# A change to a kernel

A Trainium2 kernel in raw Bass. Each change is traced through the code before it is run; then its result is given, and at the end why.

## The inputs

From the reference program:

~~~python
kernel_name = 'mk_gnn_preln_d2_gnn_r16_19786e'
_drawn_inputs = setup_inputs
def setup_inputs(seed: int=0):
    np.random.seed(seed)
    _w = jnp.asarray
    def _rec_inputs():
        import jax
        import jax.numpy as jnp
        _gk = jax.random.key(seed)
        x = -0.0001978 + 0.9998 * jax.random.normal(jax.random.fold_in(_gk, 1), (6250, 128), jnp.float32)
        _s = jax.random.randint(jax.random.fold_in(_gk, 2), (100000,), 0, 6250, jnp.int32)
        _d = jax.random.randint(jax.random.fold_in(_gk, 3), (100000,), 0, 6250, jnp.int32)
        _loop = jnp.arange(6250, dtype=jnp.int32)
        src = jnp.concatenate([_s, _d, _loop])
        dst = jnp.concatenate([_d, _s, _loop])
        _o = jnp.argsort(dst, stable=True)
        src = src[_o]
        dst = dst[_o]
        return (x, src, dst)
    x, src, dst = _rec_inputs()
    def _L0_gnn_setup():
        import jax, jax.numpy as jnp
        import numpy as np
        N_NODES = 3125
        N_EDGES = 50000
        D_MODEL = 128
        N_HEAD = 8
        key = jax.random.key(seed)
        k_e, k_x, k_q, k_k, k_v = jax.random.split(key, 5)
        bound = float(np.sqrt(6.0 / (D_MODEL + D_MODEL)))
        return {'edge_index': jax.random.randint(k_e, (2, N_EDGES), 0, N_NODES, dtype=jnp.int64), 'embeds': jax.random.normal(k_x, (N_NODES, D_MODEL), dtype=jnp.float32), 'Wq': jax.random.uniform(k_q, (D_MODEL, D_MODEL), jnp.float32, -bound, bound), 'Wk': jax.random.uniform(k_k, (D_MODEL, D_MODEL), jnp.float32, -bound, bound), 'Wv': jax.random.uniform(k_v, (D_MODEL, D_MODEL), jnp.float32, -bound, bound), 'gamma': jnp.ones((D_MODEL,), jnp.float32), 'beta': jnp.zeros((D_MODEL,), jnp.float32), 'n_head': N_HEAD}
    _L0_gnn_all = _L0_gnn_setup()
    _L0_gnn_in = {k: v for k, v in _L0_gnn_all.items() if k in ('Wq', 'Wk', 'Wv', 'gamma', 'beta')}
    del _L0_gnn_all
    def _L1_gnn_setup():
        import jax, jax.numpy as jnp
        import numpy as np
        N_NODES = 2500
        N_EDGES = 40000
        D_FEAT = 128
        key = jax.random.key(seed)
        k1, k2, k3, k4 = jax.random.split(key, 4)
        x = jax.random.normal(k1, (N_NODES, D_FEAT), dtype=jnp.float32)
        beta = jax.random.uniform(k2, (1,), dtype=jnp.float32)
        row = jax.random.randint(k3, (N_EDGES,), 0, N_NODES)
        col = (row + 1 + jax.random.randint(k4, (N_EDGES,), 0, N_NODES - 1)) % N_NODES
        edge_index = jnp.stack([row, col]).astype(jnp.int64)
        return {'x': x, 'beta': beta, 'edge_index': edge_index}
    _L1_gnn_all = _L1_gnn_setup()
    _L1_gnn_in = {k: v for k, v in _L1_gnn_all.items() if k in ('beta',)}
    del _L1_gnn_all
    return {'x': x, 'src': src, 'dst': dst, 'L0_gnn_Wq': _L0_gnn_in['Wq'], 'L0_gnn_Wk': _L0_gnn_in['Wk'], 'L0_gnn_Wv': _L0_gnn_in['Wv'], 'L0_gnn_gamma': _L0_gnn_in['gamma'], 'L0_gnn_beta': _L0_gnn_in['beta'], 'L1_gnn_beta': _L1_gnn_in['beta']}
def setup_inputs(seed=0):
    import zlib
    import numpy as np
    out = dict(_drawn_inputs(seed))
    spreads = {'L0_gnn_gamma': (1.0, 0.2), 'L0_gnn_beta': (0.0, 0.1)}
    factors = {}
    for name, (base, spread) in spreads.items():
        noise = np.random.default_rng([zlib.crc32(name.encode()), seed]).standard_normal(out[name].shape)
        drawn = base * np.exp(spread * noise) if base else spread * noise
        out[name] = jnp.asarray(drawn.astype(out[name].dtype))
    for name, factor in factors.items():
        out[name] = (out[name] * factor).astype(out[name].dtype)
    return out
~~~

## The kernel

This version passes the check below. Parts that the changes do not touch are left out, as marked.

~~~python
import concourse.bass as bass
from concourse import mybir
from contextlib import ExitStack
P = 128
N = 6250
D = 128
HEADS = 8
HD = D // HEADS
E = 206250
NBLK = (N + P - 1) // P
NPAD = NBLK * P
NBUK = NBLK + 1
TAIL = N - (NBLK - 1) * P
LASTB = NBLK - 1
STEP = 10
CHUNK = 90
SPC = CHUNK // STEP
SIGN_AT, STAGE_AT, ROWS_AT, ADDR_AT, HOT_AT, ROWI_AT = 1, 2, 5, 7, 3, 8
# ... lines 19 to 24 stand in the diff
CSTORE = 3
NCHUNK = 18
COLS = NCHUNK * CHUNK
LASTROW = E - (P - 1) * COLS
PAD_SRC = P * NBLK
BATCH = 10
BATCHES = CHUNK // BATCH
BRING = 3
GT = 4
GE = GT * P
ROW = 16
OWN = 1 << (P * CHUNK + NBUK * (ROW - 1) + ROW * P - 1).bit_length()
CG = (P * CHUNK + NBUK * (ROW - 1) + ROW * P - 1) // (ROW * P)
UPG = 4
UW = GE // UPG
UNITS = (E + NBLK * (ROW - 1 + UW - 1)) // UW
GROUPS = -(-UNITS // UPG)
# ... lines 42 to 45 left out
ROOM = CG * P * ROW
KEY, MARK, SRC_BIT = 16, 128, 1 << 30
KEYS, LOCS = (1 << 13) - 1, (1 << 8) - 1
RING0 = 8
RING1 = 12
NEAR = 4
SLABS = -(-NT // P)
WHOLE = NT // P
REST = NT - WHOLE * P
LOADS = ((0, 4), (4, 8), (8, SLABS))
FILL_STEP = (N - SLABS * P) // (P - 1)
SOON = 4
IDS0, IDS1 = 4, 4
TRIO = 3
FOUR = 4
QUADS = -(-GROUPS // FOUR)
# ... lines 62 to 67 left out
PART = 7
PARTS = NBLK // PART
EARLY = 4
AW0 = D + HEADS
AW1 = D + 1
TW = D + 2
# ... lines 74 to 76 left out
i32 = mybir.dt.int32
ALU = mybir.AluOpType
ACT = mybir.ActivationFunctionType
AX_X = mybir.AxisListType.X
ds = bass.ds
def need(eng, semaphore, value):
    if isinstance(value, int) and value <= 0:
        return
    eng.wait_ge(semaphore, value)
# ... lines 86 to 94 left out
def under(ap, n):
    return ap.unsqueeze(1).broadcast_to((ap.shape[0], n, ap.shape[1]))
def sort_and_project(nc, mem, dram, ins):
    src, dst, x, wq, wk, wv, gamma, beta, cos_beta = ins
    with ExitStack() as ctx:
        def sb(name, shape, dt=f32):
            return ctx.enter_context(nc.sbuf_tensor(name, shape, dt))
        def sem(name):
            return ctx.enter_context(nc.semaphore(name))
        iota, ident, x_sb, q_sb, s_go = mem["iota"], mem["ident"], mem["x"], mem["q"], mem["go"]
        h_sb = mem["h"][:, 0:NBLK * D].rearrange("p (t f) -> p t f", f=D)
        slots, loc_f, blkid, gb_sb, cb_sb = mem["slots"], mem["loc"], mem["blkid"], mem["gb"], mem["cb"]
        PS = mem["psum"]
# ... lines 108 to 111 left out
        blk_b = sb("blk_b", [P, COLS], bf16)
        pk_f = sb("pk_f", [P, COLS])
        tri = sb("tri", [P, P])
        tri_b = sb("tri_b", [P, P], bf16)
        rest_b = sb("rest_b", [P, P], bf16)
        less_b = sb("less_b", [P, P], bf16)
        bidiag = sb("bidiag", [P, P])
        ones_b = sb("ones_b", [P, 1], bf16)
        ones_2 = sb("ones_2", [2, P], bf16)
# ... lines 121 to 124 left out
        stat = sb("stat", [P, 4, NBLK])
        row_no = mem["slot_words"][:, 0:CG * P].bitcast(f32)
        hot_words = mem["acc"][:, 0:3 * NBUK * CHUNK // 2].bitcast(bf16)
        hot = hot_words[:, 0:2 * NBUK * CHUNK].rearrange("p (r b c) -> p r b c", r=2, c=CHUNK)
        bucket_no = hot_words[:, 2 * NBUK * CHUNK:3 * NBUK * CHUNK].rearrange("p (b c) -> p b c", c=CHUNK)
# ... lines 130 to 143 left out
        cnt_row = part_room[0:1, :].rearrange("p (r k n) -> p r k n", r=2, k=CSTORE)
        to_part = part_room.bitcast(bf16)[:, 0:BRING * P * BATCH].rearrange("p (k n c) -> p k n c", k=BRING, c=BATCH)
        cnt = sb("cnt", [NBUK, NCHUNK * STEP])
        off = sb("off", [NBUK, NCHUNK * STEP])
        off_i = sb("off_i", [NBUK, 2, NCHUNK * STEP], i32)
        off_parts = sb("off_parts", [NBUK, 2, NCHUNK * STEP], bf16)
        offrow = sb("offrow", [2, 2, NBUK * STEP], bf16)
        addr = sb("addr", [P, 2, CG], i32)
        stage = sb("stage", [P, 2, CG * ROW])
        bk = sb("bk", [NBUK, 4])
        bk_i = sb("bk_i", [NBUK, 2], i32)
        n_i = sb("n_i", [NBUK, 2, NCHUNK], i32)
        edges = sb("edges", [NBUK, NCHUNK])
        rows = sb("rows", [NBUK, NCHUNK])
        before = sb("before", [NBUK, NCHUNK])
        first = sb("first", [NBUK, NCHUNK])
        edge = sb("edge", [NBUK, NCHUNK])
        delta = sb("delta", [NBUK, NCHUNK])
        step_d = sb("step_d", [NBUK, NCHUNK])
        step_i = sb("step_i", [NBUK, 2, NCHUNK], i32)
        step_b = sb("step_b", [NBUK, NCHUNK, 3], bf16)
        row_f = sb("row_f", [P, CG])
        gid = sb("gid", [1, UPG, GROUPS])
        h_now = sb("h_now", [P, 2, QT, D])
        hT = sb("hT", [P, QT * P])
        kv = sb("kv", [P, 2, QT, 2 * D])
        cnt_ps = [PS[0:1, 512 * k:512 * k + NBUK * STEP] for k in range(4)]
# ... lines 171 to 177 stand in the diff
        hT_ps = PS[:, 2048:2048 + QT * P]
        qkv_ps = [PS[:, 2560 + 512 * k:2560 + 512 * k + 3 * D] for k in range(QT)]
        qkv_all = PS[:, 2560:2560 + 512 * QT].rearrange("p (k f) -> p k f", f=512)
        s_const = sem("s_const")
        s_pool = sem("s_pool")
        s_pads = sem("s_pads")
        s_src, s_dst, s_x, s_w, s_gb = (sem(n) for n in ("s_src", "s_dst", "s_x", "s_w", "s_gb"))
        s_filler = sem("s_filler")
        s_filled = sem("s_filled")
        s_prep = sem("s_prep")
        s_hot = sem("s_hot")
# ... lines 189 to 195 stand in the diff
        s_pknow = sem("s_pknow")
        s_equal = sem("s_equal")
        s_gcount = sem("s_gcount")
        s_base = sem("s_base")
# ... lines 200 to 203 left out
        s_gid = sem("s_gid")
        s_gidread = sem("s_gidread")
        s_offc = sem("s_offc")
        s_offd = sem("s_offd")
        s_row = [sem("s_row0"), sem("s_row1")]
        s_rank = sem("s_rank")
        s_ranked = sem("s_ranked")
# ... lines 211 to 219 left out
        s_scat = [sem("s_scat0"), sem("s_scat1")]
        s_mean = sem("s_mean")
        s_sq = sem("s_sq")
        s_var = sem("s_var")
        s_std = sem("s_std")
        s_scale = sem("s_scale")
# ... lines 226 to 254 left out
        def load_ends(eng, tile, edges, done):
            for a, b in ((0, 96), (96, 112), (112, P - 1)):
                if a == 96:
                    eng.wait_ge(s_pads, 2)
                eng.dma_start(tile[a:b, :], edges[a * COLS:b * COLS].rearrange("(p c) -> p c", c=COLS)).then_inc(done, 16)
            eng.dma_start(tile[P - 1:P, 0:LASTROW],
                          edges[(P - 1) * COLS:E].rearrange("(p c) -> p c", p=1)).then_inc(done, 16)
        @block.sync
        def _(sp):
            load_ends(sp, src_i, src, s_src)
            sp.wait_ge(s_filler, 2)
            sp.dma_start(words_in(dram, 0, WHOLE), filler[:, 0:WHOLE, :]).then_inc(s_filled, 16)
            sp.dma_start(last_words(dram), filler[0:REST, WHOLE, :]).then_inc(s_filled, 16)
            for k, w in enumerate((wq, wk, wv)):
                sp.dma_start(w_sb[:, k * D:(k + 1) * D], w).then_inc(s_w, 16)
            for k, w in enumerate((gamma, beta)):
                sp.dma_start(gb_sb[:, k, :], w.rearrange("(o f) -> o f", o=1).broadcast_to((P, D))).then_inc(s_gb, 16)
# ... lines 272 to 290 stand in the diff
                    if tiles:
                        s, first_tile, n = tiles
                        sp.wait_ge(s_hnow, s + 1)
                        sp.dma_start(h_sb[:, ds(first_tile, n), :], h_now[:, half, 0:n, :]).then_inc(s_hd[half], 16)
# ... lines 295 to 301 left out
            def loads(t, r):
                if not (isinstance(t, int) and t == NCHUNK // 2 - 1):
                    sp.wait_ge(s_rank, SPC * (2 * t + r) + 1)
                    sp.dma_start(offrow[:, r:r + 1, :], dram["offs"][:, ds(2 * t + r + 2, 1), :]).then_inc(s_row[r], 16)
# ... lines 306 to 310 left out
            sp.wait_ge(s_gb, 48)
            sp.wait_ge(s_filled, 32)
        @block.gpsimd
        def _(pool):
# ... lines 315 to 349 left out
            def scatters(t, r, part):
# ... lines 351 to 356 left out
                for g in range(per * part, per * (part + 1)):
                    pool.indirect_dma_start(
                        out=words_of, out_offset=bass.IndirectOffsetOnAxis(ap=addr[:, r, g:g + 1], axis=0),
                        in_=stage[:, r, g * ROW:(g + 1) * ROW], in_offset=None).then_inc(s_scat[r], 16)
            def chunk(t, r):
                ch = 2 * t + r
                for n, b in enumerate(POOLED_AT):
# ... lines 364 to 366 left out
                    nc.gpsimd.tensor_tensor(to_place[:, k, :, :].rearrange("p c n -> p n c"), is_place[:, k, :, :],
                                            under(pk_now[:, r, BATCH * b:BATCH * (b + 1)], CG * ROW),
                                            ALU.mult).then_inc(s_pooled, 1)
                    if b in SCATTER_AT and r == 1:
                        scatters(t, 0, SCATTER_AT.index(b))
                    elif b in SCATTER_AT and not (isinstance(t, int) and t == 0):
                        scatters(t - 1, 1, SCATTER_AT.index(b))
            every_chunk(pool, chunk)
            for part in range(len(SCATTER_AT)):
                scatters(NCHUNK // 2 - 1, 1, part)
            for r in range(2):
# ... lines 378 to 385 stand in the diff
                need(pe, s_cntrow, ch - 3)
                for m in range(SPC):
# ... lines 388 to 396 stand in the diff
            pe.wait_ge(s_stepb, 1)
            for k in range(UPG):
# ... lines 399 to 418 stand in the diff
                pe.wait_ge(s_stepb, 1)
                need(pe, s_rowsread, ch)
                for g in range(CG):
                    last = nc.tensor.matmul(row_ps[:, 3 * g:3 * g + 3], start[0:NBUK, g * P:(g + 1) * P],
                                            step_b[:, ds(ch, 1), :].rearrange("p o k -> p (o k)"),
                                            start=True, stop=True)
                last.then_inc(s_rows, 1)
            def project(tiles, half, turn):
                s, first_tile, n = tiles
                if turn:
                    pe.wait_ge(s_gidread, 1)
# ... lines 430 to 434 left out
                else:
                    pe.wait_ge(s_hTc, s + 1)
                    pe.wait_ge(s_gidread, 1)
# ... lines 438 to 442 left out
            def chunk(t, r):
                ch, following, next_but_one = 2 * t + r, after(t, r, 1), after(t, r, 2)
                need(pe, s_stage, ch - 1)
                for b in range(BATCHES):
# ... lines 447 to 456 left out
                    if b in POOLED_AT:
                        pe.wait_ge(s_pooled, len(POOLED_AT) * ch + POOLED_AT.index(b) + 1)
# ... lines 459 to 461 left out
                        last = nc.tensor.matmul(place_ps[r], to_part[:, k, :, c], pieces[:, k, c, :],
                                                start=(b == 0 and c == 0), stop=(b == BATCHES - 1 and c == BATCH - 1))
# ... lines 464 to 470 stand in the diff
                rank(0, 1, m)
            pe.wait_ge(s_w, 48)
            every_chunk(pe, chunk)
# ... lines 474 to 479 stand in the diff
            act.dma_start(x_sb[0:TAIL, LASTB, :], x[LASTB * P:N, :]).then_inc(s_x, 16)
            def squares(a, b):
                act.wait_ge(s_mean, len(MEANS_AT))
                for t in range(a, min(b, NBLK)):
                    nc.scalar.activation(q_sb[:, t, :], x_sb[:, t, :], ACT.Square, bias=stat[:, 0, t:t + 1],
# ... lines 485 to 491 stand in the diff
                    per = -(-NBLK // (NCHUNK - SQUARES_AT))
                    squares(per * (ch - SQUARES_AT), per * (ch - SQUARES_AT + 1))
            act.wait_ge(s_var, 1)
            nc.scalar.activation(stat[:, 2, :], stat[:, 1, :], ACT.Sqrt).then_inc(s_std, 1)
            act.wait_ge(s_scale, 1)
            act.wait_ge(s_gid, 1)
            act.wait_ge(s_packed, 1)
            act.wait_ge(s_edge, 1)
            act.wait_ge(s_const, 10)
            def sign_of(t, r):
                nc.scalar.activation(pk_now[:, r, :], pk_f[:, ds(CHUNK * (2 * t + r), CHUNK)],
                                     ACT.Copy).then_inc(s_pknow, 1)
                nc.scalar.activation(start[0:NBUK, 0:CG * P], row_no[0:NBUK, :], ACT.Sign,
                                     bias=edge[:, ds(2 * t + r, 1)]).then_inc(s_sign, 1)
# ... lines 506 to 558 left out
        def _(dve):
            nc.vector.memset(src_i[96:P, LASTROW:COLS], PAD_SRC).then_inc(s_pads, 1)
            nc.vector.memset(dst_i[96:P, LASTROW:COLS], 0).then_inc(s_pads, 1)
            nc.vector.memset(x_sb[:, LASTB, :], 0.0).then_inc(s_pads, 1)
            nc.vector.memset(ones_b[:, :], 1.0).then_inc(s_prep, 1)
            nc.vector.memset(ones_2[:, :], 1.0).then_inc(s_prep, 1)
            tt, ts, stt = nc.vector.tensor_tensor, nc.vector.tensor_scalar, nc.vector.scalar_tensor_tensor
            lsr = ALU.logical_shift_right
            link = Chain(dve, mem["links"])
            scratch = pk_f[:, :].bitcast(i32)
# ... lines 569 to 588 stand in the diff
            link(ts(place_no[:, :, :], over(iota[:, :], BATCH), float(OWN // P), None, ALU.add))
            dve.wait_ge(s_dst, 64)
# ... lines 591 to 621 stand in the diff
            link(stt(step_d[:, :].unsqueeze(2), first[:, :].unsqueeze(2), float(ROW), off_k[:, :, 0:1],
                     ALU.mult, ALU.subtract))
            link(tt(off_i[:, 0, :].rearrange(by_chunk, c=STEP), off_k, over(step_d[:, :], STEP), ALU.add))
# ... lines 625 to 630 stand in the diff
            stt(delta[:, :], delta[:, :], keep[0:NBUK, :], room[0:NBUK, :], ALU.mult, ALU.add).then_inc(s_delta, 1)
            ts(ge[0:NBLK, :], iota_g[0:NBLK, :], bk[0:NBLK, 2:3], None, ALU.is_ge).then_inc(s_ge, 1)
            link(nc.vector.tensor_copy(mem["unit0"][:, :], bk[0:NBLK, 2:3]))
            dve.wait_ge(s_step, 1)
            link(nc.vector.tensor_copy(step_i[:, 0, :], step_ps))
            for k, shifts in enumerate((16, 8, 0)):
                if k < 2:
                    asr = ALU.arith_shift_right
                    link(ts(step_i[:, 1, :], step_i[:, 0, :], shifts, None, asr))
                    link(ts(step_i[:, 1, :], step_i[:, 1, :], shifts, None, ALU.logical_shift_left))
                    link(nc.vector.tensor_copy(step_b[:, :, k:k + 1], step_i[:, 1, :].unsqueeze(2)))
# ... lines 642 to 647 stand in the diff
                one_hot(r, CHUNK * (2 * t + r)).then_inc(s_hot, 1)
            def pick(t, r, m):
                q = SPC * (2 * t + r) + m
                dve.wait_ge(s_rank, q + 1)
                need(dve, s_split, 6 * (2 * t + r - 1) + 1)
                nc.vector.reduce_max(pos_f[:, m * STEP:(m + 1) * STEP], rank_ps.rearrange("p (b c) -> p c b", c=STEP),
                                     AX_X).then_inc(s_ranked, 1)
            def row_numbers(t, r):
                dve.wait_ge(s_rows, 2 * t + r + 1)
                need(dve, s_addr, 2 * t + r)
                nc.vector.reduce_sum(row_f[:, :], row_ps.rearrange("p (g k) -> p g k", k=3), AX_X).then_inc(s_rowsread, 1)
            def split(t, r):
                ch = 2 * t + r
                n = 6 * ch
                dve.wait_ge(s_ranked, SPC * (ch + 1))
                nc.vector.tensor_copy(pos[:, :], pos_f[:, :]).then_inc(s_split, 1)
                dve.wait_ge(s_split, n + 1)
                ts(pos_r[:, :], pos[:, :], ROW.bit_length() - 1, P - 1, lsr, ALU.bitwise_and).then_inc(s_split, 1)
                ts(pos_g[:, :], pos[:, :], (ROW * P).bit_length() - 1, ROW.bit_length() - 1,
                   lsr, ALU.logical_shift_left).then_inc(s_split, 1)
                ts(pos_s[:, :], pos[:, :], ROW - 1, None, ALU.bitwise_and).then_inc(s_split, 1)
                dve.wait_ge(s_split, n + 4)
                tt(place_b[:, r, :], pos_g[:, :], pos_s[:, :], ALU.add).then_inc(s_split, 1)
                ts(part_of[:, r, :], pos_r[:, :], float(OWN // P), None, ALU.add).then_inc(s_split, 1)
# ... lines 672 to 676 left out
            def chunk(t, r):
                ch, following, next_but_one = 2 * t + r, after(t, r, 1), after(t, r, 2)
                dve.wait_ge(s_split, 6 * ch + 6)
                for b in range(BATCHES):
                    k, q, col = b % BRING, BATCHES * ch + b, BATCH * b
                    dve.wait_ge(s_used, q + 1)
                    tt(is_place[:, k, :, :], under(place_b[:, r, col:col + BATCH], CG * ROW),
                       place_no[:, 0:CG * ROW, :], ALU.is_equal).then_inc(s_equal, 1)
                    if following:
                        pick(*following, b)
                    tt(to_part[:, k, :, :], under(part_of[:, r, col:col + BATCH], P),
                       place_no[:, :, :], ALU.is_equal).then_inc(s_topart, 1)
# ... lines 689 to 694 left out
                    for half in range(2):
                        tiles = tiles_of(t, r, half)
                        if tiles and b == PROJECT_AT[half] + 2:
                            s, first_tile, n = tiles
                            dve.wait_ge(s_qkv, s + 1)
                            nc.vector.tensor_copy(q_sb[:, ds(first_tile, n), :],
# ... lines 701 to 720 stand in the diff
        step(i, i % ring, i // ring)
    with eng.Fori(peel, whole) as t:
        for u in range(ring):
# ... lines 724 to 728 left out
class BlockNumbers:
    def __init__(self, nc, eng, blkid, ring, span, ahead):
        self.nc, self.eng, self.blkid = nc, eng, blkid
        self.ring, self.span, self.ahead = ring, span, ahead
        self.turn, self.part, self.first, self.held = None, None, None, ()
    def __call__(self, i, u, t, h):
        part = u // self.span
# ... lines 736 to 781 left out
def hand_names(dram):
    per, step = P // GT, HAND1 * GT // (P // 4)
    rows = dram["names"].rearrange("k a c -> (k a) c")
    return rows[2 * step - 1:step * (HANDS1 + 1):step, :].rearrange("(o n) c -> o n c", o=1)
def layer0_edges(nc, mem, dram):
    with ExitStack() as ctx:
        def sb(name, shape, dt=f32):
            return ctx.enter_context(nc.sbuf_tensor(name, shape, dt))
        def sem(name):
            return ctx.enter_context(nc.semaphore(name))
        iota, ident, q_sb, s_go = mem["iota"], mem["ident"], mem["q"], mem["go"]
        slots, loc_f, blkid, acc = mem["slots"], mem["loc"], mem["blkid"], mem["acc"]
        acc = acc[:, 0:NBLK * AW0]
        part_no = mem["part_no"]
        PS = mem["psum"]
        G = sb("kv_rows", [P, RING0, GT, 2 * D])
        idx = sb("idx_ring", [P, RING0, GT], i32)
        hot = sb("hot0", [P, NEAR, GE])
        hotT = sb("hotT0", [P, NEAR, GE])
        own = sb("own0", [P, RING0, GE], u8)
        rows = sb("rows0", [FOUR, RING0 // FOUR, GE], bf16)
# ... lines 803 to 808 left out
        Q_ps = [PS[:, 512 * k:512 * k + GE] for k in range(NEAR)]
        B_ps = [PS[:, 512 * k:512 * k + GE] for k in (4, 5)]
        S_ps = [PS[:, 512 * k:512 * k + HALF * AW0].rearrange("p (h f) -> p h f", h=HALF) for k in (6, 7)]
        tile_ps = PS[:, 0:SLABS * P].rearrange("p (k e) -> p k e", e=P)
        word_ps = PS[:, 2048:2048 + SLABS * P].rearrange("p (k e) -> p k e", e=P)
        words = hot.rearrange("p r e -> p (r e)")[:, 0:SLABS * P].rearrange("p (k c) -> p k c", c=P)
        s_ids = sem("s_ids0")
# ... lines 816 to 821 stand in the diff
        s_turned = sem("s_turned0")
        s_bytile = sem("s_bytile0")
        s_stored = sem("s_stored0")
        s_row = [sem(f"s_row0_{k}") for k in range(RING0 // FOUR)]
        s_pick = sem("s_pick")
        s_spread = sem("s_spread0")
        s_hot = sem("s_hot0")
# ... lines 829 to 885 left out
        def _(act):
# ... lines 887 to 895 left out
            act.wait_ge(s_decoded, 1)
# ... lines 897 to 914 left out
        def _(pe):
            for n, (a, b) in enumerate(LOADS):
                pe.wait_ge(s_words[n], 32 if b == SLABS else 16)
                for k in range(a, b):
# ... lines 919 to 925 stand in the diff
            last.then_inc(s_turned, 1)
            pe.wait_ge(s_bytile, 2)
            pe.wait_ge(s_pick, 1)
            block_3_on = BlockNumbers(nc, pe, blkid, RING0, IDS0, 3)
            def step(i, u, t):
# ... lines 931 to 944 left out
                if inside(i - 3):
                    k = (u - 3) % NEAR
                    pe.wait_ge(s_vx, i - 2)
                    pe.wait_ge(s_hot, i - 2)
# ... lines 949 to 956 left out
        def _(dve):
            nc.vector.tensor_copy(pick_row[:, :, :], over(ident[0:FOUR, 0:FOUR], P)).then_inc(s_pick, 1)
            link = Chain(dve, mem["links"])
            flat_ps = word_ps.rearrange("p k e -> p (k e)").bitcast(i32)
# ... lines 961 to 972 stand in the diff
            def add_unit(i, u, t, h):
                g = i - 4
# ... lines 975 to 977 left out
                need(dve, s_acc, UPG * g + h)
                sums = acc[:, ds(blk * AW0, AW0)]
                nc.vector.tensor_tensor(sums, sums, S_ps[h // HALF][:, h % HALF, :], ALU.add).then_inc(s_acc, 1)
            def step(i, u, t):
                if inside(i + 4):
# ... lines 983 to 987 left out
                    nc.vector.tensor_scalar(hotT[:, k, :], B_ps[u % 2], part_no[:, 0:1], None,
                                            ALU.is_equal).then_inc(s_hotT, 1)
                if inside(i):
# ... lines 991 to 993 left out
                    nc.vector.tensor_tensor(prod[:, :].rearrange("p (j f) -> p j f", f=D),
                                            Q_ps[u % NEAR].rearrange("p (j f) -> p j f", f=D),
                                            G[:, u % RING0, :, 0:D], ALU.mult).then_inc(s_prod, 1)
# ... lines 997 to 1026 left out
def between_layers(nc, mem, dram):
    with ExitStack() as ctx:
        def sb(name, shape, dt=f32):
            return ctx.enter_context(nc.sbuf_tensor(name, shape, dt))
        def sem(name):
            return ctx.enter_context(nc.semaphore(name))
        x_sb, q_sb, gb, cb = mem["x"], mem["q"], mem["gb"], mem["cb"]
        h_sb = mem["h"][:, 0:NBLK * D].rearrange("p (t f) -> p t f", f=D)
        acc = mem["acc"][:, 0:NBLK * AW0].rearrange("p (t f) -> p t f", f=AW0)
# ... lines 1036 to 1045 left out
        s_sq = sem("s_sq1")
        s_var = sem("s_var1")
        s_std = sem("s_std1")
# ... lines 1049 to 1057 left out
        def _(sp):
            rows = dram["h1"].rearrange("(t p) f -> p t f", p=P)
# ... lines 1060 to 1099 left out
        def _(dve):
            link = Chain(dve, mem["links"])
            tt, ts = nc.vector.tensor_tensor, nc.vector.tensor_scalar
            heads = "p t (h d) -> p t h d"
            def mean_of(src, a, b):
                link(nc.vector.reduce_sum(mean[:, a:b], src[:, a:b, :], AX_X))
                ts(nmean[:, a:b], mean[:, a:b], -1.0 / D, None, ALU.mult).then_inc(s_mean, 1)
            def scale_of(n, eps):
                dve.wait_ge(s_sq, PARTS * n)
                dve.wait_ge(s_mean, PARTS * n)
                ts(var[:, :], var[:, :], 1.0 / D, eps, ALU.mult, ALU.add).then_inc(s_var, 1)
                dve.wait_ge(s_std, n)
                link(nc.vector.reciprocal(rstd[:, :], std[:, :]))
                tt(shift[:, :], nmean[:, :], rstd[:, :], ALU.mult).then_inc(s_rstd, 1)
            link(ts(rden[:, :, :], acc[:, :, D:AW0], 1e-8, None, ALU.add))
            link(nc.vector.reciprocal(rden[:, :, :], rden[:, :, :]))
            for c in range(PARTS):
                a, b = PART * c, PART * (c + 1)
                link(tt(q_sb[:, a:b, :].rearrange(heads, d=HD), acc[:, a:b, 0:D].rearrange(heads, d=HD),
                        rden[:, a:b, :].unsqueeze(3).broadcast_to((P, PART, HEADS, HD)), ALU.mult))
                link(tt(q_sb[:, a:b, :], q_sb[:, a:b, :], h_sb[:, a:b, :], ALU.add))
                mean_of(q_sb, a, b)
            nc.vector.memset(table[:, :, D:D + 1], 1.0)
            scale_of(1, 1e-6)
            for c in range(PARTS):
# ... lines 1125 to 1130 stand in the diff
            def table_of(n):
                a, b = halves[n]
                dve.wait_ge(s_std, n + 3)
                link(ts(std[:, a:b], std[:, a:b], 1e-30, None, ALU.max))
                link(nc.vector.reciprocal(rstd[:, a:b], std[:, a:b]))
                nc.vector.tensor_copy(table[:, a:b, D + 1:TW], rstd[:, a:b].unsqueeze(2)).then_inc(s_tab, 1)
            for c in range(PARTS):
# ... lines 1138 to 1141 left out
                if c in (EARLY - 1, PARTS - 1):
                    last.then_inc(s_var, 1)
# ... lines 1144 to 1155 left out
def layer1_edges(nc, mem, dram):
    with ExitStack() as ctx:
        def sb(name, shape, dt=f32):
            return ctx.enter_context(nc.sbuf_tensor(name, shape, dt))
        def sem(name):
            return ctx.enter_context(nc.semaphore(name))
        iota, ident, q_sb, s_go = mem["iota"], mem["ident"], mem["q"], mem["go"]
        slots, loc_f, blkid, cb = mem["slots"], mem["loc"], mem["blkid"], mem["cb"]
        acc = mem["h"]
        hotT = mem["acc"][:, 0:RING1 * GE].rearrange("p (r e) -> p r e", e=GE)
        PS = mem["psum"]
# ... lines 1167 to 1173 left out
        hot = sb("hot1", [P, RING1, P, GT], bf16)
# ... lines 1175 to 1195 left out
        first_ps = [PS[:, 512 * k:512 * k + GROUPS] for k in range(UPG)]
# ... lines 1197 to 1204 left out
        s_hot = sem("s_hot1")
# ... lines 1206 to 1313 left out
        def _(pe):
# ... lines 1315 to 1317 left out
            for k in range(UPG):
                part = starts[:, GROUPS * k:GROUPS * (k + 1)]
# ... lines 1320 to 1363 left out
        def _(dve):
# ... lines 1365 to 1398 left out
            def step(i, u, t):
# ... lines 1400 to 1423 left out
                if inside(i - 4):
                    w, v = (u - 4) % RING1, (u - 4) % SOON
                    before = 0.0 if isinstance(i, int) and i == 4 else tops[:, (u - 5) % RING1, UPG - 1, 1:2]
# ... lines 1427 to 1446 left out
def finish(nc, mem, out):
    with ExitStack() as ctx:
# ... lines 1449 to 1451 left out
        x_sb, q_sb = mem["x"], mem["q"]
        acc = mem["h"][:, :].rearrange("p (t f) -> p t f", f=AW1)
# ... lines 1454 to 1456 left out
        def _(dve):
# ... lines 1458 to 1460 left out
            for a, b in ((0, half), (half, NBLK)):
                link(nc.vector.tensor_tensor(q_sb[:, a:b, :], acc[:, a:b, 0:D], over(den[:, a:b], D), ALU.mult))
                nc.vector.tensor_tensor(q_sb[:, a:b, :], q_sb[:, a:b, :], x_sb[:, a:b, :], ALU.add).then_inc(s_res, 1)
# ... lines 1464 to 1470 left out
            sp.dma_start(out[LASTB * P:N, :], q_sb[0:TAIL, LASTB, :]).then_inc(s_out, 16)
            sp.wait_ge(s_out, 48)
_INS = ["x", "src", "dst", "L0_gnn_Wq", "L0_gnn_Wk", "L0_gnn_Wv", "L0_gnn_gamma", "L0_gnn_beta", "L1_gnn_beta"]
# ... lines 1474 to 1480 stand in the diff
        "names": nc.dram_tensor("tile_names", (WHOLE, 4, P), i32).ap(),
        "kv": nc.dram_tensor("kv_table", (NPAD, 2 * D), f32).ap(),
        "h1": nc.dram_tensor("h1_table", (NPAD, TW), f32).ap(),
    }
    with ExitStack() as ctx:
        def sb(name, shape, dt=f32):
            return ctx.enter_context(nc.sbuf_tensor(name, shape, dt))
        mem = {
# ... lines 1489 to 1495 left out
            "blkid": sb("blkid", [1, UNITS], i32),
            "acc": sb("acc", [P, max(NBLK * AW0, 3 * CHUNK * NBUK // 2)]),
            "gb": sb("gb_sb", [P, 2, D]),
# ... lines 1499 to 1502 left out
            "psum": ctx.enter_context(nc.psum_tensor("psum", [P, 4096], f32)),
        }
        mem["go"] = ctx.enter_context(nc.semaphore("s_go"))
        mem["links"] = {"semaphore": ctx.enter_context(nc.semaphore("s_links")), "count": 0}
# ... lines 1507 to 1526 left out
~~~

## The check

Each version is built for the chip and then run in the instruction-level simulator with its race detector on. The run must end, and the outputs must be finite and agree with the reference within bounds. A version can fail by a data race, a semaphore race, a deadlock, NaN or inf, wrong values, a read of memory that it has not written, or a refusal by the build. The simulator fills memory that was never written with NaN and refuses most reads of bytes that still belong to an earlier tile. The race detector takes semaphore waits and drains, with what follows from them, as order. Queue order serves between TensorE's matmuls and transposes, except in the row-tile case below; on another engine it does not order a compute instruction's write after an earlier compute instruction's read, whatever the distance. It also counts as data races, when nothing orders them, two engines on one PSUM bank and 32-partition quadrant, reads included; two matmuls from different row tiles of one tiling mode into one bank and quadrant; and two Pool instructions in which different Q7 cores both read or both write the same 16 partitions, the cores being counted from each operand's start partition. A wait on an engine's compute instruction covers its earlier compute instructions. Most reads of SBUF or PSUM bytes last written under another tensor's name are refused, padding included.

## Change 1, to the kernel above

~~~diff
--- before.py
+++ after.py
@@ -19,6 +19,8 @@
 POOLED_AT = (1, 3, 5, 7)
 SCATTER_AT = (3, 5, 7)
 MULTIPLIED = CHUNK // STEP - len(POOLED_AT)
+LAST_COUNTED = 2
+GID_AT = 5
 TURN_AT, PROJECT_AT, MEANS_AT, SQUARES_AT = (0, 4), (2, 6), (5, 6, 7), 9
 LEAD, PEEL = 2, 2
 QT = 2
@@ -171,7 +173,7 @@
         place_ps = [PS[:, 512 * k:512 * k + 2 * CG * ROW] for k in range(2)]
         rank_ps = PS[:, 1024:1024 + NBUK * STEP]
         row_ps = PS[:, 1536:1536 + 3 * CG]
-        base_ps = PS[0:NBUK, 2048:2049]
+        base_ps = PS[0:NBUK, 2560:2561]
         first_ps = PS[0:NBUK, 2050:2050 + NCHUNK]
         step_ps = PS[0:NBUK, 2080:2080 + NCHUNK]
         gid_ps = PS[0:1, 2048:2048 + 512 * UPG].rearrange("p (k n) -> p k n", k=UPG)[:, :, 0:GROUPS]
@@ -189,7 +191,6 @@
         s_cnt = sem("s_cnt")
         s_cntrow = sem("s_cntrow")
         s_cntd = [sem("s_cntd0"), sem("s_cntd1")]
-        s_cntb = sem("s_cntb")
         s_packed = sem("s_packed")
         s_edge = sem("s_edge")
         s_sign = sem("s_sign")
@@ -272,19 +273,19 @@
             sp.dma_start(cb_sb[:, 0:1], cos_beta.rearrange("(o f) -> o f", o=1).broadcast_to((P, 1))).then_inc(s_gb, 16)
             for g in range(NCHUNK // CSTORE):
                 sp.wait_ge(s_cntrow, CSTORE * (g + 1))
-                sp.dma_start(dram["counts"][g * CSTORE:(g + 1) * CSTORE, :].rearrange("(o k) n -> o k n", o=1),
-                             cnt_row[:, g % 2, :, :]).then_inc(s_cntd[g % 2], 16)
+                for k in range(CSTORE):
+                    ch = (g * CSTORE + k + LAST_COUNTED) % NCHUNK
+                    sp.dma_start(cnt[:, ch * STEP:(ch + 1) * STEP],
+                                 cnt_row[:, g % 2, k, :].rearrange("o (b j) -> o b j", j=STEP)).then_inc(s_cntd[g % 2], 16)
+            sp.wait_ge(s_offc, 1)
             for r in range(2):
-                sp.wait_ge(s_cntd[r], 16 * (NCHUNK // CSTORE // 2))
-            sp.dma_start(cnt[:, :].rearrange("b (k j) -> b k j", j=STEP),
-                         dram["counts"].rearrange("k (b j) -> b k j", j=STEP)).then_inc(s_cntb, 16)
-            sp.wait_ge(s_offc, 1)
+                for part in range(2):
+                    sp.dma_start(offrow[part:part + 1, r, :].rearrange("o (b j) -> o b j", j=STEP),
+                                 off_parts[:, part, r * STEP:(r + 1) * STEP]).then_inc(s_row[r], 16)
             for part in range(2):
                 sp.dma_start(dram["offs"][part].rearrange("k (b j) -> b k j", j=STEP),
                              off_parts[:, part, :].rearrange("b (k j) -> b k j", j=STEP)).then_inc(s_offd, 16)
             sp.wait_ge(s_offd, 32)
-            for r in range(2):
-                sp.dma_start(offrow[:, r:r + 1, :], dram["offs"][:, r:r + 1, :]).then_inc(s_row[r], 16)
             def stores(t, r):
                 for half in range(2):
                     tiles = tiles_of(t, r, half)
@@ -378,8 +379,7 @@
                 pool.wait_ge(s_scat[r], 16 * CG * (NCHUNK // 2))
         @block.tensor
         def _(pe):
-            pe.wait_ge(s_const, 9)
-            pe.wait_ge(s_prep, 5)
+            pe.wait_ge(s_prep, 2)
             pe.sem_inc(s_used, BRING)
             for ch in range(NCHUNK):
                 pe.wait_ge(s_hot, ch + 1)
@@ -388,9 +388,28 @@
                     last = nc.tensor.matmul(cnt_ps[ch % 4], ones_b[:, :], hot[:, ch % 2, :, m * STEP:(m + 1) * STEP],
                                             start=(m == 0), stop=(m == SPC - 1))
                 last.then_inc(s_cnt, 1)
+            pe.wait_ge(s_const, 9)
+            pe.wait_ge(s_prep, 5)
+            pe.wait_ge(s_gcount, 1)
+            nc.tensor.matmul(first_ps, tri[0:NBUK, 0:NBUK], rows[:, :], start=True, stop=True).then_inc(s_base, 1)
             pe.wait_ge(s_gcount, 2)
-            nc.tensor.matmul(base_ps, tri[0:NBUK, 0:NBUK], bk[:, 1:2], start=True, stop=True)
-            nc.tensor.matmul(first_ps, tri[0:NBUK, 0:NBUK], rows[:, :], start=True, stop=True).then_inc(s_base, 1)
+            nc.tensor.matmul(base_ps, tri[0:NBUK, 0:NBUK], bk[:, 1:2], start=True, stop=True).then_inc(s_base, 1)
+            pe.wait_ge(s_cntrow, NCHUNK)
+            pe.wait_ge(s_hot, NCHUNK)
+            def rank(t, r, m):
+                ch = 2 * t + r
+                need(pe, s_ranked, SPC * ch + m)
+                if m == 0:
+                    pe.wait_ge(s_hot, NCHUNK - LAST_COUNTED + ch + 1)
+                    pe.wait_ge(s_row[r], 16 * t + 32)
+                    nc.tensor.matmul(rank_ps, ones_2[:, :], offrow[:, r, :], start=True, stop=False)
+                else:
+                    for part in (rest_b, less_b):
+                        nc.tensor.matmul(rank_ps, part[:, :], hot[:, r, :, (m - 1) * STEP:m * STEP],
+                                         start=False, stop=True, skip_group_check=True)
+                nc.tensor.matmul(rank_ps, tri_b[:, :], hot[:, r, :, m * STEP:(m + 1) * STEP],
+                                 start=False, stop=True, skip_group_check=m > 0).then_inc(s_rank, 1)
+            rank(0, 0, 0)
             pe.wait_ge(s_delta, 1)
             nc.tensor.matmul(step_ps, bidiag[0:NBUK, 0:NBUK], delta[:, :], start=True, stop=True).then_inc(s_step, 1)
             pe.wait_ge(s_ge, 1)
@@ -399,20 +418,6 @@
                 last = nc.tensor.matmul(gid_ps[:, k, :], ones_b[0:NBLK, :], ge[0:NBLK, GROUPS * k:GROUPS * (k + 1)],
                                         start=True, stop=True)
             last.then_inc(s_gid, 1)
-            pe.wait_ge(s_cntrow, NCHUNK)
-            def rank(t, r, m):
-                ch = 2 * t + r
-                need(pe, s_ranked, SPC * ch + m)
-                if m == 0:
-                    pe.wait_ge(s_hot, NCHUNK + ch + 1)
-                    pe.wait_ge(s_row[r], 16 * t + 16)
-                    nc.tensor.matmul(rank_ps, ones_2[:, :], offrow[:, r, :], start=True, stop=False)
-                else:
-                    for part in (rest_b, less_b):
-                        nc.tensor.matmul(rank_ps, part[:, :], hot[:, r, :, (m - 1) * STEP:m * STEP],
-                                         start=False, stop=True, skip_group_check=True)
-                nc.tensor.matmul(rank_ps, tri_b[:, :], hot[:, r, :, m * STEP:(m + 1) * STEP],
-                                 start=False, stop=True, skip_group_check=m > 0).then_inc(s_rank, 1)
             def rows_of(t, r):
                 ch = 2 * t + r
                 pe.wait_ge(s_sign, ch + 1)
@@ -464,7 +469,7 @@
                     last.then_inc(s_used, 1)
                     if following and b == ROWS_AT:
                         rows_of(*following)
-            for m in range(SPC):
+            for m in range(1, SPC):
                 rank(0, 0, m)
             rows_of(0, 0)
             for m in range(LEAD):
@@ -474,6 +479,7 @@
             pe.wait_ge(s_rowsread, NCHUNK)
         @block.scalar
         def _(act):
+            act.wait_ge(s_src, 64)
             load_ends(act, dst_i, dst, s_dst)
             act.dma_start(x_sb[:, 0:LASTB, :], x[0:LASTB * P, :].rearrange("(t p) f -> p t f", p=P)).then_inc(s_x, 16)
             act.wait_ge(s_pads, 3)
@@ -485,7 +491,7 @@
                                          accum_out=stat[:, 1, t:t + 1]).then_inc(s_sq, 1)
             for ch in range(NCHUNK):
                 g = ch // CSTORE
-                need(act, s_cntd[g % 2], 16 * (g // 2))
+                need(act, s_cntd[g % 2], 16 * CSTORE * (g // 2))
                 act.wait_ge(s_cnt, ch + 1)
                 nc.scalar.activation(cnt_row[:, g % 2, ch % CSTORE, :], cnt_ps[ch % 4], ACT.Copy).then_inc(s_cntrow, 1)
                 if ch >= SQUARES_AT:
@@ -569,20 +575,23 @@
             dve.wait_ge(s_src, 64)
             link(ts(scratch, src_i[:, :], 7, None, lsr))
             link(nc.vector.tensor_copy(blk_b[:, :], scratch))
+            dve.wait_ge(s_const, 1)
+            def one_hot(r, col):
+                return tt(hot[:, r, :, :], under(blk_b[:, ds(col, CHUNK)], NBUK), bucket_no, ALU.is_equal)
+            for n in range(2):
+                one_hot(n % 2, CHUNK * (n + LAST_COUNTED)).then_inc(s_hot, 1)
             dve.wait_ge(s_const, 9)
             stt(tri_b[:, :], ident[:, :], float(OWN), tri[:, :], ALU.mult, ALU.add).then_inc(s_prep, 1)
             ts(less_b[:, :], ident[:, :], -float(OWN), None, ALU.mult).then_inc(s_prep, 1)
             ts(rest_b[:, :], tri[:, :], -1.0, 1.0, ALU.mult, ALU.add).then_inc(s_prep, 1)
             dve.wait_ge(s_filler, 1)
             ts(fill_i, fill_i, KEY, SRC_BIT, ALU.logical_shift_left, ALU.bitwise_or).then_inc(s_filler, 1)
-            def one_hot(r, col):
-                return tt(hot[:, r, :, :], under(blk_b[:, ds(col, CHUNK)], NBUK), bucket_no, ALU.is_equal)
-            for ch in range(NCHUNK):
-                need(dve, s_cnt, ch - 1)
-                one_hot(ch % 2, CHUNK * ch).then_inc(s_hot, 1)
-                if ch in MEANS_AT:
-                    a = MEANS_AT.index(ch) * NBLK // len(MEANS_AT)
-                    b = (MEANS_AT.index(ch) + 1) * NBLK // len(MEANS_AT)
+            for n in range(2, NCHUNK):
+                need(dve, s_cnt, n - 1)
+                one_hot(n % 2, CHUNK * ((n + LAST_COUNTED) % NCHUNK)).then_inc(s_hot, 1)
+                if n in MEANS_AT:
+                    a = MEANS_AT.index(n) * NBLK // len(MEANS_AT)
+                    b = (MEANS_AT.index(n) + 1) * NBLK // len(MEANS_AT)
                     dve.wait_ge(s_x, 32)
                     link(nc.vector.reduce_sum(stat[:, 0, a:b], x_sb[:, a:b, :], AX_X))
                     ts(stat[:, 0, a:b], stat[:, 0, a:b], -1.0 / D, None, ALU.mult).then_inc(s_mean, 1)
@@ -591,31 +600,19 @@
             link(ts(src_i[:, :], src_i[:, :], P - 1, (SRC_BIT >> KEY) + MARK, ALU.bitwise_and, ALU.bitwise_or))
             link(ts(scratch, dst_i[:, :], KEY, SRC_BIT, ALU.logical_shift_left, ALU.bitwise_or))
             tt(scratch, scratch, src_i[:, :], ALU.bitwise_or).then_inc(s_packed, 1)
-            dve.wait_ge(s_sq, NBLK)
-            ts(stat[:, 1, :], stat[:, 1, :], 1.0 / D, 1e-5, ALU.mult, ALU.add).then_inc(s_var, 1)
-            dve.wait_ge(s_std, 1)
-            link(nc.vector.reciprocal(stat[:, 3, :], stat[:, 2, :]))
-            tt(stat[:, 0, :], stat[:, 0, :], stat[:, 3, :], ALU.mult).then_inc(s_scale, 1)
             dve.wait_ge(s_packed, 1)
             by_chunk = "p (k c) -> p k c"
-            dve.wait_ge(s_cntb, 16)
+            for r in range(2):
+                dve.wait_ge(s_cntd[r], 16 * CSTORE * (NCHUNK // CSTORE // 2))
             link(nc.vector.reduce_sum(edges[:, :], cnt[:, :].rearrange(by_chunk, c=STEP), AX_X))
             link(ts(n_i[:, 0, :], edges[:, :], float(ROW - 1), None, ALU.add))
             link(ts(n_i[:, 1, :], n_i[:, 0, :], ROW.bit_length() - 1, None, lsr))
             nc.vector.tensor_copy(rows[:, :], n_i[:, 1, :]).then_inc(s_gcount, 1)
             dve.wait_ge(s_gcount, 1)
-            link(nc.vector.reduce_sum(bk[:, 0:1], edges[:, :], AX_X))
-            link(ts(bk_i[:, 0:1], bk[:, 0:1], float(ROW - 1 + UW - 1), None, ALU.add))
-            link(ts(bk_i[:, 1:2], bk_i[:, 0:1], UW.bit_length() - 1, None, lsr))
-            nc.vector.tensor_copy(bk[:, 1:2], bk_i[:, 1:2]).then_inc(s_gcount, 1)
             link(nc.vector.memset(off[:, :], 0.0))
             link(nc.vector.tensor_tensor_scan(off[:, :], cnt[:, :], off[:, :], 0.0, ALU.add, ALU.add))
             link(tt(off[:, :], off[:, :], cnt[:, :], ALU.subtract))
-            link(nc.vector.memset(delta[:, :], 0.0))
-            link(nc.vector.tensor_tensor_scan(before[:, :], edges[:, :], delta[:, :], 0.0, ALU.add, ALU.add))
-            link(tt(before[:, :], before[:, :], edges[:, :], ALU.subtract))
             dve.wait_ge(s_base, 1)
-            link(nc.vector.tensor_copy(bk[:, 2:3], base_ps))
             link(nc.vector.tensor_copy(first[:, :], first_ps))
             ts(edge[:, :], first[:, :], -1.0, 0.5, ALU.mult, ALU.add).then_inc(s_edge, 1)
             off_k = off[:, :].rearrange(by_chunk, c=STEP)
@@ -625,6 +622,15 @@
             link(ts(off_i[:, 1, :], off_i[:, 0, :], 255, None, ALU.bitwise_and))
             link(nc.vector.tensor_copy(off_parts[:, 1, :], off_i[:, 1, :]))
             tt(off_parts[:, 0, :], off_i[:, 0, :], off_i[:, 1, :], ALU.subtract).then_inc(s_offc, 1)
+            link(nc.vector.reduce_sum(bk[:, 0:1], edges[:, :], AX_X))
+            link(ts(bk_i[:, 0:1], bk[:, 0:1], float(ROW - 1 + UW - 1), None, ALU.add))
+            link(ts(bk_i[:, 1:2], bk_i[:, 0:1], UW.bit_length() - 1, None, lsr))
+            nc.vector.tensor_copy(bk[:, 1:2], bk_i[:, 1:2]).then_inc(s_gcount, 1)
+            link(nc.vector.memset(delta[:, :], 0.0))
+            link(nc.vector.tensor_tensor_scan(before[:, :], edges[:, :], delta[:, :], 0.0, ALU.add, ALU.add))
+            link(tt(before[:, :], before[:, :], edges[:, :], ALU.subtract))
+            dve.wait_ge(s_base, 2)
+            link(nc.vector.tensor_copy(bk[:, 2:3], base_ps))
             link(ts(bk[:, 3:4], bk[:, 2:3], float(UW), None, ALU.mult))
             link(stt(delta[:, :], first[:, :], -float(ROW), before[:, :], ALU.mult, ALU.add))
             link(ts(delta[:, :], delta[:, :], bk[:, 3:4], None, ALU.add))
@@ -642,6 +648,11 @@
                     link(tt(step_i[:, 0, :], step_i[:, 0, :], step_i[:, 1, :], ALU.subtract))
                 else:
                     nc.vector.tensor_copy(step_b[:, :, k:k + 1], step_i[:, 0, :].unsqueeze(2)).then_inc(s_stepb, 1)
+            dve.wait_ge(s_sq, NBLK)
+            ts(stat[:, 1, :], stat[:, 1, :], 1.0 / D, 1e-5, ALU.mult, ALU.add).then_inc(s_var, 1)
+            dve.wait_ge(s_std, 1)
+            link(nc.vector.reciprocal(stat[:, 3, :], stat[:, 2, :]))
+            tt(stat[:, 0, :], stat[:, 0, :], stat[:, 3, :], ALU.mult).then_inc(s_scale, 1)
             def hot_of(t, r):
                 need(dve, s_rank, SPC * (2 * t + r - 1))
                 need(dve, s_ranked, SPC * (2 * t + r - 1))
@@ -701,20 +712,20 @@
                                                   qkv_all[:, 0:n, 0:D]).then_inc(s_q, 1)
                 if following:
                     split(*following)
-            hot_of(0, 0)
-            hot_of(0, 1)
             for m in range(SPC):
                 pick(0, 0, m)
+                if m == GID_AT:
+                    dve.wait_ge(s_gid, 1)
+                    link(ts(gid[:, :, :], gid_ps, -1.0, None, ALU.add))
+                elif m == GID_AT + 1:
+                    nc.vector.tensor_copy(blkid.rearrange("p (k n) -> p k n", k=UPG), gid[:, :, :]).then_inc(s_gidread, 1)
             split(0, 0)
             row_numbers(0, 0)
-            dve.wait_ge(s_gid, 1)
-            link(ts(gid[:, :, :], gid_ps, -1.0, None, ALU.add))
-            nc.vector.tensor_copy(blkid.rearrange("p (k n) -> p k n", k=UPG), gid[:, :, :]).then_inc(s_gidread, 1)
             every_chunk(dve, chunk)
             dve.wait_ge(s_gidread, 1)
             dve.wait_ge(s_q, 2 * (NCHUNK - 4))
-            dve.wait_ge(s_gb, 48)
-            link(tt(x_sb[:, :, :], x_sb[:, :, :], under(gb_sb[:, 1, :], NBLK), ALU.add))
+            dve.wait_ge(s_scat[1], 16 * CG * (NCHUNK // 2))
+            link(nc.vector.memset(mem["acc"][:, 0:NBLK * AW0], 0.0))
 def walk(eng, step, ring, first=-2, drain=4, peel=1):
     whole = (GROUPS - ring) // ring
     for i in range(first, peel * ring):
@@ -816,6 +827,7 @@
         s_words = [sem(f"s_words_{k}") for k in range(len(LOADS))]
         s_across = sem("s_across")
         s_decoded = sem("s_decoded")
+        s_local = sem("s_local")
         s_idx = sem("s_idx0")
         s_gat = [sem(f"s_gat0_{k}") for k in range(RING0)]
         s_part = sem("s_part0")
@@ -919,7 +931,7 @@
                     w = min(P, NT - k * P)
                     last = nc.tensor.transpose(word_ps[:, k, 0:w], words[0:w, k, :], ident[0:w, 0:w])
                 last.then_inc(s_across, 1)
-            pe.wait_ge(s_decoded, len(LOADS))
+            pe.wait_ge(s_local, len(LOADS))
             for k in range(SLABS):
                 w = min(P, NT - k * P)
                 last = nc.tensor.transpose(tile_ps[0:w, k, :], loc_f[:, k * P:k * P + w], ident[:, :])
@@ -961,12 +973,12 @@
             for n, (a, b) in enumerate(LOADS):
                 a, b = a * P, min(b * P, NT)
                 dve.wait_ge(s_across, n + 1)
-                link(nc.vector.tensor_scalar(loc_f[:, a:b].bitcast(i32), flat_ps[:, a:b], LOCS, None, ALU.bitwise_and))
-                link(nc.vector.tensor_scalar(loc_f[:, a:b], loc_f[:, a:b].bitcast(i32), -float(MARK), None, ALU.add))
                 nc.vector.tensor_scalar(slots[:, a:b], flat_ps[:, a:b], KEY, KEYS, ALU.logical_shift_right,
                                         ALU.bitwise_and).then_inc(s_decoded, 1)
+                link(nc.vector.tensor_scalar(loc_f[:, a:b].bitcast(i32), flat_ps[:, a:b], LOCS, None, ALU.bitwise_and))
+                nc.vector.tensor_scalar(loc_f[:, a:b], loc_f[:, a:b].bitcast(i32), -float(MARK), None,
+                                        ALU.add).then_inc(s_local, 1)
             nc.vector.tensor_scalar(names, names, KEY, KEYS, ALU.logical_shift_right, ALU.bitwise_and).then_inc(s_decoded, 1)
-            link(nc.vector.memset(acc[:, :], 0.0))
             dve.wait_ge(s_part, 1)
             dve.wait_ge(s_ids, 16 * 4)
             block_4_back = BlockNumbers(nc, dve, blkid, RING0, IDS0, -4)
@@ -1125,6 +1137,7 @@
                 a, b = PART * c, PART * (c + 1)
                 dve.wait_ge(s_norm, c + 1)
                 link(tt(q_sb[:, a:b, :], q_sb[:, a:b, :], under(gb[:, 0, :], PART), ALU.mult))
+                link(tt(x_sb[:, a:b, :], x_sb[:, a:b, :], under(gb[:, 1, :], PART), ALU.add))
                 link(tt(x_sb[:, a:b, :], x_sb[:, a:b, :], q_sb[:, a:b, :], ALU.add))
                 mean_of(x_sb, a, b)
             scale_of(2, 1e-5)
@@ -1474,7 +1487,6 @@
 def program(nc, x, src, dst, wq, wk, wv, gamma, beta, cos_beta, out):
     dram = {
         "sorted": nc.dram_tensor("sorted_edges", (WORDS + NCHUNK * ROOM,), f32).ap(),
-        "counts": nc.dram_tensor("column_counts", (NCHUNK, NBUK * STEP), f32).ap(),
         "offs": nc.dram_tensor("column_offsets", (2, NCHUNK, NBUK * STEP), bf16).ap(),
         "loc_rows": nc.dram_tensor("loc_rows", (GROUPS, GE), bf16).ap(),
         "own": nc.dram_tensor("own_rows", (QUADS, P, FOUR * GE), u8).ap(),
~~~

### Trace

1. Hunks in order.
 (a) Constants `LAST_COUNTED = 2`, `GID_AT = 5`.
 (b) `base_ps` moves from column 2048 (bank 4) to 2560 (bank 5).
 (c) `s_cntb` goes.
 (d) SP: per-chunk DMAs `cnt_row` to `cnt`, and direct DMAs `off_parts` to `offrow`; DRAM `counts` goes.
 (e) PE: early wait `s_prep` 2; `first_ps` and `base_ps` matmuls split; `rank(0, 0, 0)` ahead of the step matmul; new `s_hot` and `s_row` thresholds.
 (f) ACT: waits `s_src` 64 before loading `dst`; `s_cntd` threshold times 3.
 (g) DVE: two one-hots early, rotated counting order, statistics and `bk` arithmetic moved, `hot_of(0, 0)` and `hot_of(0, 1)` dropped, `gid` read inside the picks, `acc` zeroed at the end.
 (h) Layer 0: `s_local`; `slots` decoded first; `acc` memset removed.
 (i) Between layers: beta added there.

2. Rotation. DVE iteration n writes slot n % 2 with chunk (n + 2) % 18: n=0 gives chunk 2, n=15 gives 17, n=16 gives chunk 0 in slot 0, n=17 chunk 1 in slot 1. ACT's row n is stored by SP with `ch = (g * CSTORE + k + LAST_COUNTED) % NCHUNK`, n = 3g+k: the same map. Columns 10·ch to 10·ch+10 of `cnt` over 50 partitions cover all 180 columns. Reuse: n=2 waits `s_cnt` 1, the count of slot 0's earlier content. It closes.

3. `s_hot` threshold. Chunk 0 waits 18−2+0+1 = 17, chunk 1 waits 18, chunk 2 waits 19. Without the two removed `hot_of` calls, the first later `hot_of(1, 0)` makes 19. Its overwrite of slot 0 needs `s_rank` 9 × 1, after all nine ranks of chunk 0, and PE's count matmuls are earlier instructions of the same engine. Consistent.

4. `s_cntd`. Each parity has groups 0,2,4 or 1,3,5 with three DMAs: 3·3·16 = 144. DVE waits 16·3·3 = 144. ACT at g=2 needs 48, at g=4 needs 96; group 2's DMAs start only after `s_cntrow` 9, which ACT produces after its own wait, so no foreign increment fills 48. `cnt_row` shares `part_room` with `to_part`; DVE's 144 on both semaphores precedes every `to_part` write.

5. DMA forms. The `cnt` destination is [50,10] with partitions in dim 0; the source is one partition viewed as [1,50,10]. `offrow[part:part+1, r, :]` is [1,50,10] from `off_parts` [50,10]. Element counts agree (500), dtypes agree (f32 to f32, bf16 to bf16), no later dim steps a partition. Does the leading size-1 dim get refused? The Trainium skill does not say; the DMA page chooses engines by the slowest non-size-1 dim, which only shows that such dims occur. No refusal follows from the printed lines.

6. `s_row`. Two initial DMAs give 32; each later `loads` adds 16. Rank for (t, r) waits 16t+32: t=0 32, t=1 48, t=8 160. Eight later loads per parity (t=0..7, as t=8 is skipped): 32+128 = 160. The overwrite waits `s_rank` 9·(2t+r)+1, the completion of the matmul group that reads `offrow`. `loads` also follows `s_offd` 32 on SP, so DRAM `offs` is full.

7. Deadlock search along the front. DVE: rows gives `s_gcount` 1; PE gives `first_ps`, `s_base` 1; DVE makes offsets, `s_offc` 1; SP issues the `offrow` DMAs; DVE goes on to `s_gcount` 2; PE makes `base_ps`, `s_base` 2, then waits `s_cntrow` 18, `s_hot` 18, `s_row[0]` 32. All of these are already issued without any rank. Then `s_delta`, step, `s_ge`, `s_stepb`, gid: DVE waits only `s_step` there, so it proceeds. `s_sq` 49 needs ACT's loop, fed by `s_mean` 3 from n=5,6,7; ACT then waits `s_var`, produced after. No cycle. ACT's new `s_src` 64 needs SP's loads, which need `s_pads` 2 from the first DVE memsets. No cycle.

8. Picks with gid. DVE at m=5 waits `s_gid`; PE issues gid before `rank(0, 0, 1)`, so pick 1 already follows it. At m=6 the copy raises `s_gidread`. SPC = 9 reaches both. Rank m needs `s_ranked` m, and pick m needs `s_rank` m+1: they alternate. The `gid` write is linked before the copy reads it.

9. PSUM. GROUPS: UNITS is about 1665, so 417 groups; gid covers 2048–2465, 2560–2977 and so on, over `first_ps`, `step_ps` and `base_ps`. Can PE write `base_ps` while DVE copies `first_ps`? Now banks 5 and 4, distinct. `step_ps` in bank 4 waits `s_delta`, after the linked copy of `first_ps`. Gid waits `s_ge` (after the linked copy of `base_ps`) and `s_stepb` (after `step_ps` is read). While DVE reads gid (banks 4 to 7), PE writes rank in bank 2; `project` waits `s_gidread`. `rank(0, 0, 0)` uses bank 2, once `cnt_ps[2]`; PE waits `s_cntrow` 18, so ACT's reads are done. The step matmuls between ranks clear bits only in other banks.

10. Early operands. `s_prep` 2 is met by the `ones_b` and `ones_2` memsets, in DVE order; the counting matmul needs `ones_b`. `tri`, `tri_b`, `less_b`, `rest_b` still sit behind `s_const` 9 and `s_prep` 5. `dve.wait_ge(s_const, 1)` must cover `bucket_no`; the Pool lines that write it and their order are left out, so this stays open and is not counted as a fault. Could `fill_i` share bytes with `hot`? The old loop wrote `hot` with no wait on `s_filled`, which would have raced the filler's store; hence not.

11. Moved DVE arithmetic. `delta` is zeroed by a linked memset, scanned, then rewritten; `before`, `edges`, `first` are linked. `off_parts` is complete at `s_offc`. `bk[:, 1:2]` raises `s_gcount` 2 and DVE re-reads only `bk[:, 2:3]` and `bk[:, 3:4]` after `s_base` 2. `stat[:, 0, :]` is overwritten only after `s_sq` 49, so ACT's bias reads are over.

12. Final `acc` memset, 49·136 = 6664 words over `hot` and `bucket_no` (6750 words). Is a write after DVE's own reads of `bucket_no` ordered? Each `one_hot` raised `s_hot`, PE waited on it and raised `s_rank`, and every pick waited on that: ordered through PE, and PE's reads of `hot` too. `s_scat[1]` 16·6·9 = 864 equals Pool's own final count. Layer 0's first read of `acc` comes after the link, under the same tensor. Nothing printed in this stage uses `acc` later.

13. Layer 0. PE's loc transposes wait `s_local` 3, raised by the last loc instruction of each load, which also covers the earlier `flat_ps` reads; later writes of banks 4 to 7 remain ordered. The masked write to `loc_f` is linked before the second pass. `s_decoded` still totals 4 and still follows `slots`. Whether an unprinted waiter on `s_decoded` reads `loc_f` cannot be seen; the printed reader moved to `s_local`.

14. Beta. The old add at the end of the sort stage is now per part: `x_sb + gb[:, 1, :]`, linked, before `x_sb + q_sb`. Parts of 7 times 7 cover 49 blocks. SP still waits `s_gb` 48 in the first block. The printed reads of `x_sb` before that are statistics, which take raw x.

15. Weighing. No certain fault appears. Riskiest are the early one-hot behind `s_const` 1 (unprinted producer) and the [1,50,10] to [50,10] DMAs. The riskiest printed access, the `acc` memset, is closed by the last pick's `dve.wait_ge(s_rank, q + 1)`. Forecast: a pass.

Verdict before the run: it passes the check (chance of passing: 80 in 100).

### Result

The version passed the check. It also gave the right result on a Trainium2 chip.

## Why change 1 passed

A near version failed with a data race:

~~~text
PsumBankConflict: PSUM bank conflict (core 0): PE WRITE(psum) and the earlier DVE READ(psum) both use PSUM bank 4, partitions 0-31, and nothing orders them: the earlier instruction is DVE instruction #760 and engine PE is only synchronized with DVE instructions through #757.
Prior Instruction I-6251 : DVE TensorScalarPtr out=[dt.int32@slot_words_set+1668:[[3336, 128], [1, 128]]] in=[dt.int32@psum_set+2048:[[4096, 128], [1, 128]], 255] op0=AluOpType.bitwise_and reverse0=False op1=AluOpType.bypass reverse1=False apply_transpose=False is_tensor_scalar_addr=False is_scalar_tensor_tensor=False is_tensor_tensor_scan=False negate_second_output=False  update:S[s_links]++1
[cut]
~~~

From that version to this one:

~~~diff
--- before.py
+++ after.py
@@ -55,5 +55,5 @@
 WHOLE = NT // P
 REST = NT - WHOLE * P
-LOADS = ((0, 1), (1, 8), (8, SLABS))
+LOADS = ((0, 4), (4, 8), (8, SLABS))
 FILL_STEP = (N - SLABS * P) // (P - 1)
 SOON = 4
~~~

The diff moves one PSUM tile itself. PE now writes `base_ps` after `s_gcount` 2, which DVE raises after its linked copy of `first_ps`, so that wait already orders the pair; `PS[0:NBUK, 2560:2561]` also puts `base_ps` in bank 5 and leaves `first_ps` in bank 4. By the printed waits the pair does not need that move; a version without it was not run.

The near version's run shows the place that matters. In layer 0, PE transposes slabs of words into `word_ps`, from column 2048, 128 columns a slab, so four slabs fill a bank. DVE decodes load n after `s_across` n + 1 alone, while PE goes on to the next load. With `LOADS = ((0, 4), (4, 8), (8, SLABS))` the loads occupy bank 4, bank 5, then banks 6 and 7 (the message's stride 3336, offset 1668, fits 14 slabs). With `(0, 1), (1, 8)` slabs 1 to 3 lie in bank 4 beside slab 0: the message names DVE's `bitwise_and` of 128 columns from 2048, a line this change moves behind `slots`, against a PE write there.

The deciding rule is in the message and the PSUM page alike: two engines on one bank and quadrant need an order, disjoint columns or not. `LOADS` stands unchanged in the passing kernel.

The trace in hindsight. The forecast was right. Step 9 kept `base_ps` (bank 5) and `first_ps` (bank 4) apart by bank, which is true; it did not note that `s_gcount` 2 already orders the write after the copy. Step 13 checked the transposes behind `s_local` and "later writes of banks 4 to 7", but never PE's next load against DVE's reads of `flat_ps`; the bank-aligned `LOADS` closes that. Recounted: 144, 160, 864, 6664, 6750 and 417 groups hold.

Step 10 rested on left-out Pool lines for `s_const` 1, and inferred from the old loop that `fill_i` and `hot` do not share bytes. Step 13 left unprinted waiters on `s_decoded` open. The pass settles these for the checker, and also step 5's doubt about [1,50,10] to [50,10] DMAs; the right chip result supports the DMA form.

To carry over. When one engine decodes a PSUM buffer load by load while TensorE fills the next load, check that each load boundary falls on a 2 KiB bank boundary (four 128-column fp32 slabs here), since disjoint columns in one bank and quadrant still conflict.
